# Row-index production for the first node phase's sum gathers: engine assignment and its semaphores

A Trainium2 kernel in raw Bass, reviewed for correctness before it was run.

## The reference

~~~python
import numpy as np
import jax
import jax.numpy as jnp
def _softmax(x, axis=-1):
    return jax.nn.softmax(x, axis=axis)
def _gelu(x):
    return jax.nn.gelu(x, approximate=True)
def _silu(x):
    return jax.nn.silu(x)
def _sigmoid(x):
    return jax.nn.sigmoid(x)
def _layernorm(x, axis=-1, eps=1e-05):
    m = jnp.mean(x, axis=axis, keepdims=True)
    v = jnp.var(x, axis=axis, keepdims=True)
    return (x - m) / jnp.sqrt(v + eps)
def _scatter_add(tgt, idx, src, axis=0):
    return tgt.at[idx].add(src)
def _segment_sum(src, seg, n):
    return jax.ops.segment_sum(src, seg, n)
kernel_name = 'mk_gnn_resnorm_d2_gnn_r8_c75069'
def setup_inputs(seed: int=0):
    np.random.seed(seed)
    _w = jnp.asarray
    def _rec_inputs():
        import jax
        import jax.numpy as jnp
        _gk = jax.random.key(seed)
        x = -0.000202 + 1 * jax.random.normal(jax.random.fold_in(_gk, 1), (6250, 128), jnp.float32)
        src = jax.random.randint(jax.random.fold_in(_gk, 2), (100000,), 0, 6250, jnp.int32)
        dst = jax.random.randint(jax.random.fold_in(_gk, 3), (100000,), 0, 6250, jnp.int32)
        _o = jnp.argsort(dst, stable=True)
        src = src[_o]
        dst = dst[_o]
        edge_weight = jax.random.uniform(jax.random.fold_in(_gk, 13), (100000,), jnp.float32, 0.0, 1)
        return (x, src, dst, edge_weight)
    x, src, dst, edge_weight = _rec_inputs()
    def _L0_gnn_setup():
        import jax, jax.numpy as jnp
        import numpy as np
        N_NODES = 6250
        N_EDGES = 100000
        NODE_DIM = 128
        HIDDEN = 256
        def _glorot(key, shape):
            fan_in, fan_out = (shape[0], shape[1])
            lim = np.sqrt(6.0 / (fan_in + fan_out)).astype(np.float32)
            return jax.random.uniform(key, shape, jnp.float32, -lim, lim)
        key = jax.random.key(seed)
        ks = jax.random.split(key, 12)
        node_features = jax.random.normal(ks[0], (N_NODES, NODE_DIM), jnp.float32)
        edge_index = jax.random.randint(ks[1], (2, N_EDGES), 0, N_NODES, jnp.int64)
        return {'node_features': node_features, 'edge_index': edge_index, 'Wm1': _glorot(ks[2], (2 * NODE_DIM, HIDDEN)), 'bm1': jnp.zeros((HIDDEN,), jnp.float32), 'Wm2': _glorot(ks[3], (HIDDEN, HIDDEN)), 'bm2': jnp.zeros((HIDDEN,), jnp.float32), 'Wm3': _glorot(ks[4], (HIDDEN, NODE_DIM)), 'bm3': jnp.zeros((NODE_DIM,), jnp.float32), 'Wn1': _glorot(ks[5], (2 * NODE_DIM, HIDDEN)), 'bn1': jnp.zeros((HIDDEN,), jnp.float32), 'Wn2': _glorot(ks[6], (HIDDEN, NODE_DIM)), 'bn2': jnp.zeros((NODE_DIM,), jnp.float32)}
    _L0_gnn_all = _L0_gnn_setup()
    _L0_gnn_in = {k: v for k, v in _L0_gnn_all.items() if k in ('Wm1', 'bm1', 'Wm2', 'bm2', 'Wm3', 'bm3', 'Wn1', 'bn1', 'Wn2', 'bn2')}
    del _L0_gnn_all
    def _L1_gnn_setup():
        import jax, jax.numpy as jnp
        import numpy as np
        N_NODES = 6250
        N_EDGES = 100000
        HID = 128
        key = jax.random.key(seed)
        ks = jax.random.split(key, 10)
        s_msg = 1.0 / np.sqrt(2 * HID + 1)
        s_u1 = 1.0 / np.sqrt(2 * HID)
        s_u2 = 1.0 / np.sqrt(HID)
        return {'z': jax.random.normal(ks[0], (N_NODES, HID), dtype=jnp.float32), 'edge_weight': jax.random.uniform(ks[1], (N_EDGES,), dtype=jnp.float32), 'edge_src': jax.random.randint(ks[2], (N_EDGES,), 0, N_NODES), 'edge_dst': jax.random.randint(ks[3], (N_EDGES,), 0, N_NODES), 'Wm': jax.random.normal(ks[4], (2 * HID + 1, HID), dtype=jnp.float32) * s_msg, 'bm': jax.random.normal(ks[5], (HID,), dtype=jnp.float32) * s_msg, 'W1': jax.random.normal(ks[6], (2 * HID, HID), dtype=jnp.float32) * s_u1, 'b1': jax.random.normal(ks[7], (HID,), dtype=jnp.float32) * s_u1, 'W2': jax.random.normal(ks[8], (HID, HID), dtype=jnp.float32) * s_u2, 'b2': jax.random.normal(ks[9], (HID,), dtype=jnp.float32) * s_u2}
    _L1_gnn_all = _L1_gnn_setup()
    _L1_gnn_in = {k: v for k, v in _L1_gnn_all.items() if k in ('Wm', 'bm', 'W1', 'b1', 'W2', 'b2')}
    del _L1_gnn_all
    return {'x': x, 'src': src, 'dst': dst, 'edge_weight': edge_weight, 'L0_gnn_Wm1': _L0_gnn_in['Wm1'], 'L0_gnn_bm1': _L0_gnn_in['bm1'], 'L0_gnn_Wm2': _L0_gnn_in['Wm2'], 'L0_gnn_bm2': _L0_gnn_in['bm2'], 'L0_gnn_Wm3': _L0_gnn_in['Wm3'], 'L0_gnn_bm3': _L0_gnn_in['bm3'], 'L0_gnn_Wn1': _L0_gnn_in['Wn1'], 'L0_gnn_bn1': _L0_gnn_in['bn1'], 'L0_gnn_Wn2': _L0_gnn_in['Wn2'], 'L0_gnn_bn2': _L0_gnn_in['bn2'], 'L1_gnn_Wm': _L1_gnn_in['Wm'], 'L1_gnn_bm': _L1_gnn_in['bm'], 'L1_gnn_W1': _L1_gnn_in['W1'], 'L1_gnn_b1': _L1_gnn_in['b1'], 'L1_gnn_W2': _L1_gnn_in['W2'], 'L1_gnn_b2': _L1_gnn_in['b2']}
def reference(x, src, dst, edge_weight, L0_gnn_Wm1, L0_gnn_bm1, L0_gnn_Wm2, L0_gnn_bm2, L0_gnn_Wm3, L0_gnn_bm3, L0_gnn_Wn1, L0_gnn_bn1, L0_gnn_Wn2, L0_gnn_bn2, L1_gnn_Wm, L1_gnn_bm, L1_gnn_W1, L1_gnn_b1, L1_gnn_W2, L1_gnn_b2):
    import jax
    import jax.numpy as jnp
    def _L0_gnn_ref(node_features, edge_index, Wm1, bm1, Wm2, bm2, Wm3, bm3, Wn1, bn1, Wn2, bn2):
        import jax, jax.numpy as jnp
        import numpy as np
        N_NODES = 6250
        N_EDGES = 100000
        NODE_DIM = 128
        HIDDEN = 256
        def _glorot(key, shape):
            fan_in, fan_out = (shape[0], shape[1])
            lim = np.sqrt(6.0 / (fan_in + fan_out)).astype(np.float32)
            return jax.random.uniform(key, shape, jnp.float32, -lim, lim)
        num_nodes = node_features.shape[0]
        row, col = (edge_index[0], edge_index[1])
        msg_in = jnp.concatenate([node_features[row], node_features[col]], axis=-1)
        h = jax.nn.relu(msg_in @ Wm1 + bm1)
        h = jax.nn.relu(h @ Wm2 + bm2)
        messages = h @ Wm3 + bm3
        agg = jax.ops.segment_sum(messages, col, num_segments=num_nodes)
        count = jax.ops.segment_sum(jnp.ones((messages.shape[0],), messages.dtype), col, num_segments=num_nodes)
        agg = agg / jnp.clip(count, 1.0)[:, None]
        node_in = jnp.concatenate([node_features, agg], axis=-1)
        upd = jax.nn.relu(node_in @ Wn1 + bn1) @ Wn2 + bn2
        return node_features + upd
    def _L1_gnn_ref(z, edge_weight, edge_src, edge_dst, Wm, bm, W1, b1, W2, b2):
        import jax, jax.numpy as jnp
        import numpy as np
        N_NODES = 6250
        N_EDGES = 100000
        HID = 128
        n, H = z.shape
        Wd, Ws, ww = (Wm[:H], Wm[H:2 * H], Wm[2 * H])
        msgs = z[edge_dst] @ Wd + z[edge_src] @ Ws + edge_weight[:, None] * ww[None, :] + bm
        agg = jax.ops.segment_max(msgs, edge_dst, num_segments=n)
        deg = jax.ops.segment_sum(jnp.ones_like(edge_weight), edge_dst, num_segments=n)
        agg = jnp.where(deg[:, None] > 0, agg, jnp.zeros((), dtype=z.dtype))
        W1a, W1b = (W1[:H], W1[H:])
        hidden = jax.nn.relu(z @ W1a + agg @ W1b + b1)
        return hidden @ W2 + b2
    edge_index = jnp.stack([src, dst])
    x = _layernorm(x + _L0_gnn_ref(x, edge_index, L0_gnn_Wm1, L0_gnn_bm1, L0_gnn_Wm2, L0_gnn_bm2, L0_gnn_Wm3, L0_gnn_bm3, L0_gnn_Wn1, L0_gnn_bn1, L0_gnn_Wn2, L0_gnn_bn2), axis=-1)
    x = _layernorm(x + _L1_gnn_ref(x, edge_weight, src, dst, L1_gnn_Wm, L1_gnn_bm, L1_gnn_W1, L1_gnn_b1, L1_gnn_W2, L1_gnn_b2), axis=-1)
    return x
_drawn_inputs = setup_inputs
def setup_inputs(seed=0):
    import zlib
    import numpy as np
    out = dict(_drawn_inputs(seed))
    spreads = {'L0_gnn_bm1': (0.0, 0.8),
     'L0_gnn_bm2': (0.0, 0.414),
     'L0_gnn_bm3': (0.0, 0.41),
     'L0_gnn_bn1': (0.0, 0.1),
     'L0_gnn_bn2': (0.0, 0.1)}
    factors = {'edge_weight': 8.0}
    for name, (base, spread) in spreads.items():
        noise = np.random.default_rng([zlib.crc32(name.encode()), seed]).standard_normal(out[name].shape)
        drawn = base * np.exp(spread * noise) if base else spread * noise
        out[name] = jnp.asarray(drawn.astype(out[name].dtype))
    for name, factor in factors.items():
        out[name] = (out[name] * factor).astype(out[name].dtype)
    return out
~~~

## The kernel before

This version passed the check below.

Parts that the change does not touch are left out, as marked.

~~~python
from contextlib import ExitStack
import numpy as np
import concourse.bass as bass
from concourse import mybir
from concourse.alu_op_type import AluOpType as ALU
F32 = mybir.dt.float32
F32R = mybir.dt.float32r
BF16 = mybir.dt.bfloat16
I32 = mybir.dt.int32
ACT = mybir.ActivationFunctionType
N, E, D, H = 6250, 100000, 128, 256
P = 128
T = 512
G = T // P
U = 4
IT = -(-E // (T * U))
TILES = IT * U
EP = TILES * T
ROWS = EP // P
NB = -(-N // P)
NB += NB % 2
NP = NB * P
FAR = float(NP)
RESTART = -3.0e38
EPS = 1e-5
AHEAD = 2
LATE = sum(1 for _ in range(U + AHEAD, EP // T, U))
WIN = 64
SPAN_ROWS = EP // (2 * T)
# ... lines 30 to 38 left out
def staged(eng, body, stages):
# ... lines 40 to 42 left out
    def pair(j, fixed):
        for u in range(2):
            k = 2 * j + u
            live = [not fixed or 0 <= k - s < NB for s in range(stages)]
            if any(live):
                body(k, u, live)
    for j in range(lead):
        pair(j, True)
    with eng.Fori(lead, full) as j:
        pair(j, False)
    for j in range(full, pairs):
        pair(j, True)
def col(t, i):
    return t[:, bass.ds(i, 1)] if not isinstance(i, int) else t[:, i:i + 1]
def rows(t, i, n=P):
    return t[n * i:n * i + n, :] if isinstance(i, int) else t[bass.ds(i * n, n), :]
def program(nc, d):
    ctx = ExitStack()
    with ctx:
        def sb(name, shape, dt=F32):
            return ctx.enter_context(nc.sbuf_tensor(name, shape, dt))
        def sem(name):
            return ctx.enter_context(nc.semaphore(name))
        def dram(name, shape, dt=F32):
            return nc.dram_tensor(name, shape, dt, kind="Internal").ap()
        a_t = dram("a_t", (NP, H))
        bb_t = dram("bb_t", (NP, 2 * H))
        keep_t, pen_t = dram("keep_t", (EP,), BF16), dram("pen_t", (EP,), BF16)
        rel_t = dram("rel_t", (EP,), BF16)
        scan_t = dram("scan_t", (EP * H // D, D))
        sum_t, max_t = scan_t.rearrange("(e h) f -> e (h f)", h=H // D), scan_t[0:EP, :]
        z_t, p_t = dram("z_t", (NP, D)), dram("p_t", (NP, D))
        diag = sb("diag", [P, 2 * P])
        ident = diag[:, 1:P + 1]
        below = diag[:, 0:P]
        wrap = diag[:, P:2 * P]
        wm1 = sb("wm1", [P, 2 * H])
        wm2 = sb("wm2", [P, 2, H])
        wm2_hi, wm2_lo = sb("wm2_hi", [P, 2, H], F32R), sb("wm2_lo", [P, 2, H], F32R)
        wm3 = sb("wm3", [P, 2, D])
        wn1 = sb("wn1", [P, 2, H])
        wn2 = sb("wn2", [P, 2, D])
        wd_s = sb("wd_s", [P, 2, D])
        ww = sb("ww", [1, D])
        w1 = sb("w1", [P, 2, D])
        w2 = sb("w2", [P, D])
        bm1 = sb("bm1", [P, H])
        bm2 = sb("bm2", [P, 2])
        bn1 = sb("bn1", [P, 2])
        b1 = sb("b1", [P, 1])
        bm3 = sb("bm3", [P, D])
        bn2 = sb("bn2", [P, D])
        bm = sb("bm", [P, D])
        b2 = sb("b2", [P, D])
        eps = sb("eps", [P, 1])
        node = sb("node", [P, NB])
        node_i = sb("node_i", [P, NB], I32)
        in_win, in_high = sb("in_win", [P, 1]), sb("in_high", [P, 1])
        tile_first = sb("tile_first", [1, TILES], I32)
        span = sb("span", [1, 1], I32)
        late = sb("late", [1, 1], I32)
        src = sb("src", [P, ROWS], I32)
        dst = sb("dst", [P, ROWS], I32)
        cnt = sb("cnt", [P, NB + 1])
        last_i, last = sb("last_i", [P, ROWS], I32), sb("last", [P, ROWS])
        tiles_le = sb("tiles_le", [P, NB])
        fine = sb("fine", [P, NB])
        flag = sb("flag", [P, NB])
        rcp = sb("rcp", [P, NB])
        end_f = sb("end_f", [P, NB + 2])
        idx = sb("idx", [P, 2], I32)
        s_turn, s_aggr = sem("pool_turn"), sem("dve_aggr")
        bank = [ctx.enter_context(nc.psum_tensor(f"bank{i}", [P, 512], F32)) for i in range(8)]
        with ExitStack() as sx:
            def tmp(name, shape, dt=F32):
                return sx.enter_context(nc.sbuf_tensor(name, shape, dt))
            W = EP // P
            cur_i, prev_i = tmp("cur_i", [P, W], I32), tmp("prev_i", [P, W], I32)
            cur, prev = tmp("cur", [P, W]), tmp("prev", [P, W])
            keep, pen = tmp("keep", [P, W], BF16), tmp("pen", [P, W], BF16)
            two_i, two = tmp("two_i", [SPAN_ROWS, 2 * T], I32), tmp("two", [SPAN_ROWS, 2 * T])
            rel = tmp("rel", [SPAN_ROWS, 2 * T], BF16)
            tile_last = tmp("tile_last", [1, TILES], I32)
            first_f, tile_last_f = tmp("first_f", [1, TILES]), tmp("tile_last_f", [1, TILES])
            spans, widest = tmp("spans", [1, TILES]), tmp("widest", [1, 1])
            trails, latest, late_f = tmp("trails", [1, LATE]), tmp("latest", [1, 1]), tmp("late_f", [1, 1])
            C, IN = 5, NB // 10
            xb, xt = tmp("xb", [P, 2 * C, D]), tmp("xt", [P, 2, P])
            a_s, b_s = tmp("a_s", [P, 2 * C, H]), tmp("b_s", [P, 2, H])
            bb_s = tmp("bb_s", [P, 2 * C, 2, H], F32R)
            s_diag, s_edges, s_iota, s_wm1, s_bm1, s_w = (sem("p_" + x) for x in "diag edges iota wm1 bm1 w".split())
            s_cast, s_mask, s_rel, s_mask_st, s_span, s_wm2 = (sem("p_" + x) for x in "cast mask rel mask_st span wm2".split())
            s_x = [sem(f"n0_x{h}") for h in range(2)]
            s_ast = [sem(f"n0_ast{h}") for h in range(2)]
            s_bst = [sem(f"n0_bst{h}") for h in range(2)]
            s_xt_ps, s_xt, s_ab_ps, s_a, s_b, s_bh, s_bl = (sem("n0_" + x) for x in "xt_ps xt ab_ps a b bh bl".split())
            block = sx.enter_context(nc.Block())
            def past(i, s, ahead):
                return isinstance(i, int) and i * 2 * C + s + ahead >= NB
            @block.gpsimd
            def _(pool):
                pool.memset(diag[:, :], 0.0).then_inc(s_diag, 1)
                pool.wait_ge(s_diag, 1)
                pool.affine_select(out=diag[:, :], in_=diag[:, :], compare_op=ALU.not_equal, fill=1.0, base=1,
                                   pattern=[[-1, 2 * P]], channel_multiplier=1).then_inc(s_diag, 1)
                pool.iota(node_i[:, :], pattern=[[P, NB]], base=0, channel_multiplier=1).then_inc(s_iota, 1)
                loads = [
                    (cur_i[:, :], d["dst_cur"].rearrange("(p c) -> p c", p=P)),
                    (prev_i[:, :], d["dst_prev"].rearrange("(p c) -> p c", p=P)),
                    (two_i[:, :], d["dst_cur"].rearrange("(p c) -> p c", c=2 * T)),
                    (tile_first[:, :], d["tile_first"]),
                    (tile_last[:, :], d["tile_last"]),
                    (last_i[:, :], d["dst_last"].partition_broadcast(P)),
                ]
                for out, in_ in loads:
                    pool.dma_start(out, in_).then_inc(s_edges, 16)
                weights = [(t[:, :, :], d[name].rearrange("(a p) n -> p a n", p=P)) for name, t in (
                    ("L0_gnn_Wm2", wm2), ("L0_gnn_Wm3", wm3), ("L0_gnn_Wn1", wn1), ("L0_gnn_Wn2", wn2),
                    ("L1_gnn_W1", w1))]
                weights += [(wd_s[:, :, :], d["L1_gnn_Wm"][0:2 * D, :].rearrange("(a p) n -> p a n", p=P)),
                            (ww[:, :], d["L1_gnn_Wm"][2 * D:2 * D + 1, :]), (w2[:, :], d["L1_gnn_W2"]),
                            (src[:, :], d["src"]), (dst[:, :], d["dst"])]
# ... lines 165 to 224 left out
            def _(act):
                def turned(b, s):
                    at_least(act, s_ab_ps, b - 1)
                    act.wait_ge(s_xt_ps, b + 1)
                    act.copy(xt[:, s % 2, :], bank[s % 2][:, 0:P]).then_inc(s_xt, 1)
                def high(b, s):
                    act.wait_ge(s_b, b + 1)
                    act.copy(bb_s[:, s, 0, :], b_s[:, s % 2, :]).then_inc(s_bh, 1)
                turned(0, 0)
                def body(i):
                    for s in range(2 * C):
# ... lines 236 to 240 left out
                        act.wait_ge(s_ab_ps, b + 1)
                        act.copy(a_s[:, s, :], bank[2 + s % 2][:, 0:H]).then_inc(s_a, 1)
                        if s % C == 1:
                            at_least(act, s_bst[s // C], i * 16)
# ... lines 245 to 249 left out
            def _(dve):
                dve.memset(eps[:, :], EPS)
                dve.memset(cnt[:, 0:1], 0.0)
                dve.memset(end_f[:, NB:NB + 2], 0.0)
                dve.wait_ge(s_edges, 6 * 16)
                dve.tensor_copy(cur[:, :], cur_i[:, :])
# ... lines 256 to 264 left out
                for c in range(2):
                    dve.tensor_scalar(rel[:, T * c:T * c + T], two[:, T * c:T * c + T], two[:, T * c:T * c + 1],
                                      None, ALU.subtract).then_inc(s_rel, 1)
                dve.wait_ge(s_mask, 1)
                dve.tensor_scalar(pen[:, :], keep[:, :], -RESTART, RESTART, ALU.mult, ALU.add).then_inc(s_mask, 1)
                def low(b, s):
                    dve.wait_ge(s_bh, b + 1)
# ... lines 272 to 285 left out
                low(NB - 1, 2 * C - 1)
                dve.tensor_scalar(in_high[:, :], node[:, 0:1], float(WIN), float(WIN), ALU.is_ge, ALU.mult).then_inc(s_span, 1)
                dve.tensor_tensor(spans[:, :], tile_last_f[:, :], first_f[:, :], ALU.subtract).then_inc(s_span, 1)
                dve.wait_ge(s_span, 2)
# ... lines 290 to 297 left out
                dve.wait_ge(s_span, 5)
                dve.tensor_scalar(late_f[:, :], latest[:, :], 0.0, None, ALU.max).then_inc(s_span, 1)
                dve.wait_ge(s_span, 6)
                dve.tensor_copy(late[:, :], late_f[:, :])
# ... lines 302 to 305 left out
        with ExitStack() as sx:
            def tmp(name, shape, dt=F32):
                return sx.enter_context(nc.sbuf_tensor(name, shape, dt))
# ... lines 309 to 317 left out
            pre = [bank[0:2], bank[6:8]]
            s_idx = sem("l0_idx")
            s_g = [sem(f"l0_gather{s}") for s in range(U)]
            s_keep = [sem(f"l0_keep{s}") for s in range(U)]
            s_rel = [sem(f"l0_rel{s}") for s in range(U)]
# ... lines 323 to 343 left out
            def _(pool):
                def fetch_row(b):
                    pool.wait_ge(s_row_idx, b + 1)
                    at_least(pool, s_rowf, b)
                    pool.sem_inc(s_turn, 1)
                    pool.indirect_dma_start(row_i[:, :], None, d["dst_rows"], bass.IndirectOffsetOnAxis(
                        ap=row_idx[:, :], axis=0)).then_inc(s_row, 16)
                def gathers(both):
                    def body(i):
                        for s in range(U):
                            if s == 2:
                                fetch_row(i)
                            t = i * U + s
                            pool.wait_ge(s_idx, t + 1)
                            at_least(pool, s_pre, 2 * t - 2 * U + 2)
                            pool.sem_inc(s_turn, 1)
                            for j in range(G):
                                pool.indirect_dma_start(ga[:, s, j, :], None, a_t, bass.IndirectOffsetOnAxis(
                                    ap=ia[:, s, j:j + 1], axis=0)).then_inc(s_g[s], 16)
                                if both:
                                    pool.indirect_dma_start(gb[:, s, j, :], None, bb_t, bass.IndirectOffsetOnAxis(
                                        ap=ib[:, s, j:j + 1], axis=0)).then_inc(s_g[s], 16)
                    return lambda: over(pool, body, IT)
                either(pool, gathers(False), gathers(True))
# ... lines 368 to 370 left out
            def _(sp):
                def window(base, s):
                    for part in range(2):
                        sp.dma_start(win[WIN * part:WIN * part + WIN, s, :].bitcast(F32),
                                     bb_t[bass.ds(base, WIN), H * part:H * part + H]).then_inc(s_win[s], 16)
                def loads(short):
                    def run():
                        for s in range(U):
# ... lines 379 to 400 left out
                    return run
                either(sp, loads(True), loads(False))
                for q in range(2):
                    sp.wait_ge(s_st[q], TILES // 2 * 16)
            @block.tensor
            def _(pe):
# ... lines 407 to 412 left out
                def pre_long(t, s):
                    q = s % 2
                    pe.wait_ge(s_g[s], (t - s) * 32 + 128)
                    for h in range(2):
                        at_least(pe, s_h1, 2 * t - 4 + h + 1)
# ... lines 418 to 420 left out
                def pre_short(t, s):
                    q = s % 2
                    pe.wait_ge(s_sel, t + 1)
                    pe.wait_ge(s_win[s], (t - s) * 8 + 32)
                    pe.wait_ge(s_g[s], (t - s) * 16 + 64)
                    for h in range(2):
                        at_least(pe, s_lo, 2 * t - 4 + h + 1)
# ... lines 428 to 478 left out
            def _(act):
# ... lines 480 to 496 left out
                def copy_out(t, s):
                    q = s % 2
                    at_least(act, s_st[q], ((t - q) // 2 * 16) if isinstance(t, int) else (t - q) * 8)
                    for c in range(2):
                        act.wait_ge(s_out_ps, 2 * t + c + 1)
                        act.copy(rowed[:, q, 2 * c:2 * c + 2, :].rearrange("p j f -> p (j f)"), back[c][:, :]).then_inc(s_out, 1)
                def tiles(relu1):
                    def run():
# ... lines 505 to 518 left out
            def _(dve):
                dve.memset(sc[:, 1, :, T - 1:T], 0.0).then_inc(s_zero, 1)
                for s in range(U):
                    dve.tensor_copy(ia[:, s, :], src[:, G * s:G * s + G])
                    dve.tensor_copy(ib[:, s, :], dst[:, G * s:G * s + G]).then_inc(s_idx, 1)
                dve.wait_ge(s_zero, 1)
                def selection(i, t, s):
                    dve.wait_ge(s_rel[s], i * 16 + 16)
                    at_least(dve, s_pre, 2 * t - 2)
                    dve.tensor_scalar(sel[:, s % 2, :], rel[:, s, :], in_win[:, :], None, ALU.is_equal).then_inc(s_sel, 1)
                def low_part(t, s):
                    q = s % 2
# ... lines 531 to 534 left out
                def scans(t, i, s):
# ... lines 536 to 538 left out
                    for h in range(2):
                        dve.wait_ge(s_h2, 2 * t + h + 1)
                        at_least(dve, s_scan, 2 * t - 2 + h + 1)
                        dve.tensor_tensor_scan(sc[:, q, h, :], keep[:, s, :], h2[:, q, h, :],
                                               sc[:, 1 - q, h, T - 1:T], ALU.mult, ALU.add).then_inc(s_scan, 1)
                def coarse(b):
                    at_least(dve, s_row_idx, b)
                    dve.tensor_scalar(hit[:, :], last[:, :], col(node, b), 0.0, ALU.is_le, ALU.add,
                                      accum_out=col(tiles_le, b)).then_inc(s_coarse, 1)
                    dve.wait_ge(s_coarse, b + 1)
                    at_least(dve, s_row, 16 * b)
                    dve.tensor_scalar(row_idx[:, :], col(tiles_le, b), 1.0, None, ALU.mult).then_inc(s_row_idx, 1)
                def fine_count(b):
                    dve.wait_ge(s_row, 16 * b + 16)
                    at_least(dve, s_fine, b)
                    dve.tensor_copy(row_f[:, :], row_i[:, :]).then_inc(s_rowf, 1)
                    dve.wait_ge(s_rowf, b + 1)
                    dve.tensor_scalar(row_hit[:, :], row_f[:, :], col(node, b), 0.0, ALU.is_le, ALU.add,
                                      accum_out=col(fine, b)).then_inc(s_fine, 1)
                def tiles(short):
                    def run():
# ... lines 560 to 563 left out
                        def body(i):
                            for s in range(U):
# ... lines 566 to 575 left out
                                if not ends(i, s, U):
                                    nxt = (i * U + U + s) * G
                                    dve.tensor_scalar(ia[:, s, :], src[:, bass.ds(nxt, G)], 1.0, None, ALU.mult)
                                    dve.tensor_scalar(ib[:, s, :], dst[:, bass.ds(nxt, G)], 1.0, None, ALU.mult).then_inc(s_idx, 1)
                        over(dve, body, IT)
                    return run
# ... lines 582 to 585 left out
                dve.scalar_tensor_tensor(cnt[:, 1:NB + 1], tiles_le[:, :], float(P), fine[:, :],
                                         ALU.mult, ALU.add).then_inc(s_cnt, 1)
                dve.wait_ge(s_cnt, 1)
                dve.tensor_scalar(end_f[:, 0:NB], cnt[:, 1:NB + 1], 1.0, 0.0, ALU.subtract, ALU.max)
                dve.wait_ge(s_deg_ps, 1)
                dve.tensor_tensor(fine[:, :], cnt[:, 1:NB + 1], bank[0][:, 0:NB], ALU.subtract).then_inc(s_deg, 1)
                dve.wait_ge(s_deg, 1)
                dve.tensor_scalar(flag[:, :], fine[:, :], 1.0, None, ALU.min)
                dve.tensor_scalar(tiles_le[:, :], fine[:, :], 1.0, None, ALU.max).then_inc(s_deg, 1)
                dve.wait_ge(s_deg, 2)
                dve.reciprocal(inverse[:, :], tiles_le[:, :]).then_inc(s_deg, 1)
                dve.wait_ge(s_deg, 3)
                dve.tensor_tensor(rcp[:, :], inverse[:, :], flag[:, :], ALU.mult)
        with ExitStack() as sx:
            def tmp(name, shape, dt=F32):
                return sx.enter_context(nc.sbuf_tensor(name, shape, dt))
# ... lines 602 to 612 left out
            zt, pr = tmp("zt", [P, 2, P]), tmp("pr", [P, 2, D])
            s_idx = sem("n1_idx")
            s_g = [sem(f"n1_gather{q}") for q in range(2)]
            s_xa = [sem(f"n1_xa{q}") for q in range(2)]
            s_xr = [sem(f"n1_xr{q}") for q in range(2)]
            s_zst = [sem(f"n1_zst{q}") for q in range(2)]
            s_pst = [sem(f"n1_pst{q}") for q in range(2)]
            (s_ht_ps, s_ht, s_m_ps, s_bf, s_agg, s_at_ps, s_at, s_h_ps, s_hn, s_u_ps, s_y1, s_y, s_st6, s_mv,
             s_sd, s_rs, s_z, s_zt_ps, s_zt, s_p_ps, s_p) = (sem("n1_" + x) for x in (
                 "ht_ps ht m_ps bf agg at_ps at h_ps hn u_ps y1 y st6 mv sd rs z zt_ps zt p_ps p").split())
            def loads(b, q, each=16):
                return each * ((b - q) // 2 + 1) if isinstance(b, int) else (each // 2) * (b - q) + each
            block = sx.enter_context(nc.Block())
            S = 8
            @block.gpsimd
            def _(pool):
                def step(k, u, live):
                    if live[0]:
                        pool.wait_ge(s_idx, k + 1)
                        at_least(pool, s_ht_ps, k - 1)
                        pool.sem_inc(s_turn, 1)
                        pool.indirect_dma_start(hg[:, u, :], None, sum_t, bass.IndirectOffsetOnAxis(
                            ap=idx[:, u:u + 1], axis=0)).then_inc(s_g[u], 16)
                staged(pool, step, 1)
            @block.sync
            def _(sp):
                def step(k, u, live):
                    v = 1 - u
                    if live[1]:
                        b = k - 1
                        r = rows(d["x"], b)
                        at_least(sp, s_at_ps, b - 1)
                        sp.dma_start(xa[:, v, :], r).then_inc(s_xa[v], 16)
                    if live[3]:
                        b = k - 3
                        r = rows(d["x"], b)
                        at_least(sp, s_y1, b - 1)
                        sp.dma_start(xr[:, v, :], r).then_inc(s_xr[v], 16)
                    if live[6]:
                        b = k - 6
                        r = rows(z_t, b)
                        sp.wait_ge(s_z, b + 1)
                        sp.dma_start(r, z[:, u, :]).then_inc(s_zst[u], 16)
                    if live[8]:
                        b = k - 8
                        r = rows(p_t, b)
# ... lines 659 to 665 left out
            def _(pe):
                def step(k, u, live):
                    v = 1 - u
                    if live[0]:
                        pe.wait_ge(s_g[u], loads(k, u))
                        at_least(pe, s_ht, k)
                        for h in range(2):
                            last = pe.transpose(bank[0][:, P * h:P * h + P], hg[:, u, P * h:P * h + P], ident)
                        last.then_inc(s_ht_ps, 1)
                    if live[1]:
                        b = k - 1
                        pe.wait_ge(s_ht, b + 1)
                        at_least(pe, s_agg, b)
                        for h in range(2):
                            last = pe.matmul(bank[1][:, 0:D], ht[:, v, P * h:P * h + P], wm3[:, h, :],
                                             start=(h == 0), stop=(h == 1))
                        last.then_inc(s_m_ps, 1)
                    if live[2]:
                        b = k - 2
                        pe.wait_ge(s_agg, b + 1)
                        pe.wait_ge(s_xa[u], loads(b, u))
                        at_least(pe, s_at, b)
                        pe.transpose(bank[2][:, 0:P], xa[:, u, :], ident)
                        pe.transpose(bank[2][:, P:2 * P], agg[:, u, :], ident).then_inc(s_at_ps, 1)
                    if live[3]:
                        b = k - 3
                        pe.wait_ge(s_at, b + 1)
                        at_least(pe, s_hn, 2 * b)
                        for m in range(2):
                            for h in range(2):
                                last = pe.matmul(bank[3][:, P * m:P * m + P], wn1[:, h, P * m:P * m + P],
                                                 at[:, v, P * h:P * h + P], start=(m == 0 and h == 0), stop=(m == 1 and h == 1))
                        last.then_inc(s_h_ps, 1)
                    if live[4]:
                        b = k - 4
                        pe.wait_ge(s_hn, 2 * b + 2)
                        at_least(pe, s_y, b)
                        for h in range(2):
                            last = pe.matmul(bank[4][:, 0:D], hn[:, u, P * h:P * h + P], wn2[:, h, :],
                                             start=(h == 0), stop=(h == 1))
                        last.then_inc(s_u_ps, 1)
                    if live[6]:
                        b = k - 6
                        pe.wait_ge(s_z, b + 1)
                        at_least(pe, s_zt, b)
                        pe.transpose(bank[5][:, 0:P], z[:, u, :], ident).then_inc(s_zt_ps, 1)
                    if live[7]:
                        b = k - 7
                        pe.wait_ge(s_zt, b + 1)
                        at_least(pe, s_p, b)
                        pe.matmul(bank[6][:, 0:D], zt[:, v, :], wd_s[:, 1, :], start=True, stop=True).then_inc(s_p_ps, 1)
                staged(pe, step, S)
            @block.scalar
            def _(act):
                def step(k, u, live):
                    v = 1 - u
                    if live[0]:
                        act.wait_ge(s_ht_ps, k + 1)
                        at_least(act, s_m_ps, k - 1)
                        act.copy(ht[:, u, :], bank[0][:, 0:H]).then_inc(s_ht, 1)
                    if live[2]:
                        b = k - 2
                        act.wait_ge(s_at_ps, b + 1)
                        at_least(act, s_h_ps, b - 1)
                        act.copy(at[:, u, :], bank[2][:, 0:2 * D]).then_inc(s_at, 1)
                    if live[3]:
                        b = k - 3
                        act.wait_ge(s_h_ps, b + 1)
                        at_least(act, s_u_ps, b - 1)
                        for m in range(2):
                            act.activation(hn[:, v, P * m:P * m + P], bank[3][:, P * m:P * m + P], ACT.Relu,
                                           bias=bn1[:, m:m + 1]).then_inc(s_hn, 1)
                    if live[5]:
                        b = k - 5
                        act.wait_ge(s_mv, b + 1)
                        at_least(act, s_rs, b - 1)
                        act.activation(sd[:, v:v + 1], mv[:, v, 1:2], ACT.Sqrt, bias=eps[:, :]).then_inc(s_sd, 1)
                    if live[6]:
                        b = k - 6
                        act.wait_ge(s_zt_ps, b + 1)
                        at_least(act, s_p_ps, b - 1)
                        act.copy(zt[:, u, :], bank[5][:, 0:P]).then_inc(s_zt, 1)
                    if live[7]:
                        b = k - 7
                        act.wait_ge(s_p_ps, b + 1)
                        at_least(act, s_pst[v], loads(b, v) - 16)
                        act.copy(pr[:, v, :], bank[6][:, 0:D]).then_inc(s_p, 1)
                staged(act, step, S)
            @block.vector
            def _(dve):
                def step(k, u, live):
                    v = 1 - u
                    if live[0]:
                        dve.wait_ge(s_g[u], loads(k, u))
                        dve.tensor_scalar(idx[:, u:u + 1], col(end_f, k + 2), 1.0, None, ALU.mult).then_inc(s_idx, 1)
                    if live[2]:
                        b = k - 2
                        at_least(dve, s_agg, b - 1)
                        dve.tensor_scalar(bf[:, u, :], bm3[:, :], col(flag, b), None, ALU.mult).then_inc(s_bf, 1)
                        dve.wait_ge(s_m_ps, b + 1)
                        dve.wait_ge(s_bf, b + 1)
                        at_least(dve, s_at_ps, b - 1)
                        dve.scalar_tensor_tensor(agg[:, u, :], bank[1][:, 0:D], col(rcp, b), bf[:, u, :],
                                                 ALU.mult, ALU.add).then_inc(s_agg, 1)
                    if live[5]:
                        b = k - 5
                        dve.wait_ge(s_xr[v], loads(b, v))
                        at_least(dve, s_y, b - 1)
                        dve.scalar_tensor_tensor(y1[:, v, :], xr[:, v, :], 2.0, bn2[:, :], ALU.mult, ALU.add).then_inc(s_y1, 1)
                        dve.wait_ge(s_u_ps, b + 1)
                        dve.wait_ge(s_y1, b + 1)
                        at_least(dve, s_z, b - 1)
                        dve.tensor_tensor(y[:, v, :], bank[4][:, 0:D], y1[:, v, :], ALU.add).then_inc(s_y, 1)
                        dve.wait_ge(s_y, b + 1)
                        dve.bn_stats(st6[:, v, :], y[:, v, :]).then_inc(s_st6, 1)
                        dve.wait_ge(s_st6, b + 1)
                        at_least(dve, s_sd, b - 1)
                        dve.sem_inc(s_aggr, 1)
                        dve.bn_aggr(mv[:, v, :], st6[:, v, :]).then_inc(s_mv, 1)
                    if live[6]:
                        b = k - 6
                        dve.wait_ge(s_sd, b + 1)
                        dve.reciprocal(rs[:, u:u + 1], sd[:, u:u + 1]).then_inc(s_rs, 1)
                        dve.wait_ge(s_rs, b + 1)
                        at_least(dve, s_zst[u], loads(b, u) - 16)
                        at_least(dve, s_zt_ps, b - 1)
                        dve.tensor_scalar(z[:, u, :], y[:, u, :], mv[:, u, 0:1], rs[:, u:u + 1],
                                          ALU.subtract, ALU.mult).then_inc(s_z, 1)
                for u in range(2):
                    dve.tensor_scalar(idx[:, u:u + 1], end_f[:, u:u + 1], 1.0, None, ALU.mult).then_inc(s_idx, 1)
                staged(dve, step, S)
        with ExitStack() as sx:
            def tmp(name, shape, dt=F32):
                return sx.enter_context(nc.sbuf_tensor(name, shape, dt))
            ia = tmp("ia1", [P, U, G], I32)
            gp = tmp("gp", [P, U, G, D])
            pen = tmp("pen1", [P, U, T], BF16)
            wt = tmp("wt", [1, U, T])
            sc = tmp("sc1", [P, 2, T])
            rowed = tmp("rowed1", [P, 2, G, D])
            s_idx = sem("l1_idx")
            s_g = [sem(f"l1_gather{s}") for s in range(U)]
            s_pen = [sem(f"l1_pen{s}") for s in range(U)]
            s_wt = [sem(f"l1_wt{s}") for s in range(U)]
            s_st = [sem(f"l1_store{s}") for s in range(2)]
# ... lines 811 to 824 left out
            OLDEST = 4
            PEEL = OLDEST + 1
# ... lines 827 to 854 left out
            def _(pool):
                def step(i, s, tiles, blocks):
                    t = i * U + s
                    if blocks and s == 1 and due(i, 3):
# ... lines 859 to 862 left out
                        at_least(pool, s_m1, k)
                        pool.sem_inc(s_turn, 1)
                        pool.indirect_dma_start(mg[:, :], None, max_t, bass.IndirectOffsetOnAxis(
                            ap=idx[:, 0:1], axis=0)).then_inc(s_mg, 16)
                    if tiles:
                        pool.wait_ge(s_idx, t + 1)
                        at_least(pool, s_pre, t - U + 1)
                        pool.sem_inc(s_turn, 1)
                        for j in range(G):
                            pool.indirect_dma_start(gp[:, s, j, :], None, p_t, bass.IndirectOffsetOnAxis(
                                ap=ia[:, s, j:j + 1], axis=0)).then_inc(s_g[s], 16)
                layer(pool, step)
            @block.sync
# ... lines 876 to 907 left out
            def _(pe):
                def message(t, s):
# ... lines 910 to 912 left out
                    pe.matmul(pre[q][:, :], ww[:, :], wt[:, s, :], start=True, stop=False)
                    pe.wait_ge(s_g[s], (t - s) * 16 + 64)
                    for j in range(G):
                        last = pe.matmul(pre[q][:, P * j:P * j + P], gp[:, s, j, :], ident, is_transpose=True,
# ... lines 917 to 963 left out
            def _(act):
                def step(i, s, tiles, blocks):
# ... lines 966 to 971 left out
                    if blocks and s == 2 and due(i, 3):
                        k = i - 3
                        act.wait_ge(s_at_ps, k + 1)
                        at_least(act, s_h_ps, k)
                        act.copy(at[:, :], b_turn[:, P:2 * P]).then_inc(s_at, 1)
                    if blocks and s == 3 and due(i, 3):
                        k = i - 3
# ... lines 979 to 981 left out
                    if blocks and s == 3 and due(i, 2):
                        k = i - 2
                        act.wait_ge(s_zt_ps, k + 1)
                        at_least(act, s_q_ps, 2 * k)
                        act.copy(zt[:, :], b_turn[:, 0:P]).then_inc(s_zt, 1)
                    if tiles:
                        act.wait_ge(s_out_ps, t + 1)
                        at_least(act, s_st[q], ((t - q) // 2 * 16) if isinstance(t, int) else (t - q) * 8)
                        act.copy(rowed[:, q, :, :].rearrange("p j f -> p (j f)"), back[q][:, :]).then_inc(s_out, 1)
                layer(act, step)
            @block.vector
            def _(dve):
                dve.memset(sc[:, 1, T - 1:T], 0.0).then_inc(s_zero, 1)
                for s in range(U):
                    dve.tensor_copy(ia[:, s, :], src[:, G * s:G * s + G]).then_inc(s_idx, 1)
                dve.wait_ge(s_zero, 1)
                def step(i, s, tiles, blocks):
                    t, q = i * U + s, s % 2
                    if tiles:
# ... lines 1001 to 1006 left out
                        if not final(i):
                            dve.tensor_scalar(ia[:, s, :], src[:, bass.ds((i * U + U + s) * G, G)], 1.0, None, ALU.mult).then_inc(s_idx, 1)
                    if blocks and s == 0 and due(i, 3):
                        k = i - 3
# ... lines 1011 to 1018 left out
                        at_least(dve, s_at_ps, k)
                        dve.tensor_scalar(agg[:, :], m2[:, :], col(flag, k), None, ALU.mult).then_inc(s_agg, 1)
                    if blocks and s == 1 and due(i, 4):
                        k = i - 4
# ... lines 1023 to 1025 left out
                        at_least(dve, s_ost, k * 16)
                        dve.tensor_scalar(o[:, :], y[:, :], mv[:, 0:1], rs[:, :], ALU.subtract, ALU.mult).then_inc(s_o, 1)
                    if blocks and s == 3 and due(i, 3):
                        k = i - 3
# ... lines 1030 to 1035 left out
                        dve.wait_ge(s_st6, k + 1)
                        dve.sem_inc(s_aggr, 1)
                        dve.bn_aggr(mv[:, :], st6[:, :]).then_inc(s_mv, 1)
                    if blocks and s == 3 and due(i, 2):
# ... lines 1040 to 1043 left out
                    if blocks and s == 3 and due(i, 1):
                        k = i - 1
                        at_least(dve, s_mg, k * 16)
                        dve.tensor_scalar(idx[:, 0:1], col(end_f, k), 1.0, None, ALU.mult).then_inc(s_last, 1)
                layer(dve, step)
WEIGHTS = ["L0_gnn_Wm1", "L0_gnn_bm1", "L0_gnn_Wm2", "L0_gnn_bm2", "L0_gnn_Wm3", "L0_gnn_bm3", "L0_gnn_Wn1",
           "L0_gnn_bn1", "L0_gnn_Wn2", "L0_gnn_bn2", "L1_gnn_Wm", "L1_gnn_bm", "L1_gnn_W1", "L1_gnn_b1",
           "L1_gnn_W2", "L1_gnn_b2"]
def kernel(**inputs):
# ... lines 1053 to 1084 left out
    for name, a in arrays.items():
        feed[f"in_{name}"] = a
        d[name] = nc.dram_tensor(f"in_{name}", a.shape, _mybir.dt.from_np(a.dtype), kind="ExternalInput").ap()
    d["out"] = nc.dram_tensor("out_rows", (NP, D), F32, kind="ExternalOutput").ap()
# ... lines 1089 to 1092 left out
~~~

## The change

In the first layer's node phase, the row numbers that drive the `sum_t` gathers are refreshed two blocks ahead. The change moves that refresh from VectorE to ScalarE. It sits right after the copy of the transposed gather `ht`, whose wait already shows that the previous gather on the slot has landed. VectorE is the busier engine in this phase, so it loses one wait and one small instruction per block. The first two row numbers are still seeded by VectorE before the loop.

~~~diff
--- before.py
+++ after.py
@@ -110,9 +110,9 @@
         flag = sb("flag", [P, NB])
         rcp = sb("rcp", [P, NB])
         end_f = sb("end_f", [P, NB + 2])
         idx = sb("idx", [P, 2], I32)
-        s_turn, s_aggr = sem("pool_turn"), sem("dve_aggr")
+        s_turn, s_aggr, s_act_turn = sem("pool_turn"), sem("dve_aggr"), sem("act_turn")
         bank = [ctx.enter_context(nc.psum_tensor(f"bank{i}", [P, 512], F32)) for i in range(8)]
         with ExitStack() as sx:
             def tmp(name, shape, dt=F32):
                 return sx.enter_context(nc.sbuf_tensor(name, shape, dt))
@@ -722,8 +722,10 @@
                     if live[0]:
                         act.wait_ge(s_ht_ps, k + 1)
                         at_least(act, s_m_ps, k - 1)
                         act.copy(ht[:, u, :], bank[0][:, 0:H]).then_inc(s_ht, 1)
+                        act.sem_inc(s_act_turn, 1)
+                        act.copy(idx[:, u:u + 1], col(end_f, k + 2)).then_inc(s_idx, 1)
                     if live[2]:
                         b = k - 2
                         act.wait_ge(s_at_ps, b + 1)
                         at_least(act, s_h_ps, b - 1)
@@ -754,11 +756,8 @@
             @block.vector
             def _(dve):
                 def step(k, u, live):
                     v = 1 - u
-                    if live[0]:
-                        dve.wait_ge(s_g[u], loads(k, u))
-                        dve.tensor_scalar(idx[:, u:u + 1], col(end_f, k + 2), 1.0, None, ALU.mult).then_inc(s_idx, 1)
                     if live[2]:
                         b = k - 2
                         at_least(dve, s_agg, b - 1)
                         dve.tensor_scalar(bf[:, u, :], bm3[:, :], col(flag, b), None, ALU.mult).then_inc(s_bf, 1)
~~~

## The check

The check is the build for the chip, then a run in the instruction-level simulator with its race detector on. The run must end, and the outputs must be finite and agree with the reference within bounds. The ways it can end:

A. it passes
B. a data race: two accesses to the same memory (SBUF, PSUM or DRAM) that nothing orders, a PSUM bank conflict among them
C. a semaphore race: a wait that different increments can meet, or an increment or clear that is not ordered with a wait and can change what the wait sees
D. deadlock or hang: instructions wait on each other for ever, whether the build finds the cycle, the simulator stops, or the run times out
E. NaN or inf turns up in an output or on the way
F. wrong values: finite, but they differ from the reference by more than the check allows
G. a read of memory that was never written or still holds another tile's data, or an access out of bounds
H. the build refuses the kernel: no space, an operand or instruction that the hardware rules do not allow, or a check of the builder such as low-precision accumulation
I. the chip stops the program with an error

## The review, before the run

**Slot reuse of `idx[:, u]`.** Gather k reads `idx[:, u]`. ScalarE overwrites that column for block k+2 after `act.wait_ge(s_ht_ps, k + 1)`. PE raises `s_ht_ps` for block k only after `pe.wait_ge(s_g[u], loads(k, u))`, so gather k has completed. The old direct wait on `s_g[u]` is replaced by a sound chain, and there is no write-after-read hazard.

**Who raises `s_idx`.** Before the change every increment came from VectorE: two in the prelude, then one per block. Now the prelude loop, `dve.tensor_scalar(idx[:, u:u + 1], end_f[:, u:u + 1], ...).then_inc(s_idx, 1)`, raises it twice from VectorE. `act.copy(idx[:, u:u + 1], col(end_f, k + 2)).then_inc(s_idx, 1)` raises it once per block from ScalarE. The only consumer is `pool.wait_ge(s_idx, k + 1)`.

The first increments, call them V0 and V1 from VectorE and A0, A1 from ScalarE, order as follows:
- Pool k=0 waits for 1. Only V0 can supply that, because A0 depends on gather 0.
- Gather 0 leads to `s_g[0]`, the PE transpose, `s_ht_ps` = 1, and then A0. Nothing on this path waits for V1.
- Pool k=1 waits for 2. V0 + V1 meets it, and so does V0 + A0.

V1 and A0 are on different engines with no ordering between them. The Trainium skill's architecture overview describes the engines as independent instruction streams that meet only at semaphores, so V1 being issued early is not an order.

If A0 counts as the second increment, gather 1 may read `idx[:, 1]` before VectorE wrote it. Then A1 could supply the 3 for Pool k=2 as well, so the ambiguity carries forward. In a normal run V1 lands long before A0, because a whole gather lies between, and the values would be right. A race detector that works on ordering rather than arrival time should still object.

No other wait closes this. ScalarE's step 0 waits only on `s_ht_ps` and the vacuous `at_least(act, s_m_ps, -1)`. PE's step 0 waits only on `s_g[0]` and `s_ht` at 0. VectorE never reports V1 through any other semaphore before A0. `s_act_turn` is raised and never waited on, so it orders nothing.

**Totals.** `s_idx` ends at 2 + NB and Pool's largest wait is NB, so there is no shortfall.

**Deadlock.** Pool k+2 needs ScalarE's step k. PE step k+2 needs that gather, and ScalarE step k needs only PE and VectorE work and the sync engine's `p_t` stores, all from step k or earlier. The refresh is issued before the later stages of the step. No cycle found.

**Bounds.** `k + 2` reaches NB + 1 and `end_f` has NB + 2 columns, with the last two zeroed. Safe.

**Cross-block data.** `end_f` is written by VectorE in the previous block and read by ScalarE in this one. Other tensors cross blocks the same way (`bn1`, `eps`). Safe.

**Numerics.** `end_f` holds whole numbers near 100,000 at most. The skill's ScalarE page gives FP32 internal compute, so a Copy to int32 is exact for these.

**Removed VectorE wait.** Nothing else on VectorE in this phase touches `hg` or `s_g`. The reuse of `agg`, `bf`, `y1`, `y`, `mv` and `z` keeps its own waits. Safe.

**Build.** An int32 `[P, 1]` output with a dynamic source column is ordinary. The operands are in SBUF and one more semaphore is small.

The place that deserves the least trust is Pool's second wait on `s_idx`, at value 2.

Chances: A 21%, B 9%, C 62%, D 2%, E 1%, F 2%, G 1%, H 2%, I 0%.

Forecast: C

## The result

The version failed with a semaphore race.

~~~text
SemaphoreRace: Activation (I-5147) increments semaphore 165:n1_idx from 2 to 3 and is not ordered after Pool (I-4526)'s wait for it >= 2, which can be met by DVE (I-5430) (incremented it to 2) and also by this update: on hardware the wait may pass after either.
~~~

## The repair

A later version passed the same check. Against the failing version:

~~~diff
--- before.py
+++ after.py
@@ -746,18 +746,20 @@
                         b = k - 6
                         act.wait_ge(s_zt_ps, b + 1)
                         at_least(act, s_p_ps, b - 1)
                         act.copy(zt[:, u, :], bank[5][:, 0:P]).then_inc(s_zt, 1)
                     if live[7]:
                         b = k - 7
                         act.wait_ge(s_p_ps, b + 1)
                         at_least(act, s_pst[v], loads(b, v) - 16)
                         act.copy(pr[:, v, :], bank[6][:, 0:D]).then_inc(s_p, 1)
+                for u in range(2):
+                    act.copy(idx[:, u:u + 1], end_f[:, u:u + 1]).then_inc(s_idx, 1)
                 staged(act, step, S)
             @block.vector
             def _(dve):
                 def step(k, u, live):
                     v = 1 - u
                     if live[2]:
                         b = k - 2
                         at_least(dve, s_agg, b - 1)
                         dve.tensor_scalar(bf[:, u, :], bm3[:, :], col(flag, b), None, ALU.mult).then_inc(s_bf, 1)
@@ -784,20 +786,18 @@
                     if live[6]:
                         b = k - 6
                         dve.wait_ge(s_sd, b + 1)
                         dve.reciprocal(rs[:, u:u + 1], sd[:, u:u + 1]).then_inc(s_rs, 1)
                         dve.wait_ge(s_rs, b + 1)
                         at_least(dve, s_zst[u], loads(b, u) - 16)
                         at_least(dve, s_zt_ps, b - 1)
                         dve.tensor_scalar(z[:, u, :], y[:, u, :], mv[:, u, 0:1], rs[:, u:u + 1],
                                           ALU.subtract, ALU.mult).then_inc(s_z, 1)
-                for u in range(2):
-                    dve.tensor_scalar(idx[:, u:u + 1], end_f[:, u:u + 1], 1.0, None, ALU.mult).then_inc(s_idx, 1)
                 staged(dve, step, S)
         with ExitStack() as sx:
             def tmp(name, shape, dt=F32):
                 return sx.enter_context(nc.sbuf_tensor(name, shape, dt))
             ia = tmp("ia1", [P, U, G], I32)
             gp = tmp("gp", [P, U, G, D])
             pen = tmp("pen1", [P, U, T], BF16)
             wt = tmp("wt", [1, U, T])
             sc = tmp("sc1", [P, 2, T])
~~~

## Which parts matter

Each of these was run through the same check:

- only the part of the repair at lines 755 to 755 (from `staged(act, step, S)`) of the failing version: failed with a data race ("RaceCondition: Single-core race (core 0) / WRITE(idx) without proper synchronization with prior op WRITE(idx) which is Activation instruction #1327, but this WRITE is only synchronized with Activation instructions through #1326. / Prior Instruction I-5144 : ACT TensorCopy out=[dt.int32@idx_set:[[2, 128], [1, 1]]] in=[dt.float32@end_f_set:[[52, 128], [1, 1]]]  update:S[n1_idx]++1")
- only the part of the repair at lines 793 to 794 (from `for u in range(2):`) of the failing version: deadlocked ("DeadlockException: Deadlock detected! / simulate(): machine quiescent with 10 timeline(s) still parked — deadlock: /   core 0 I-4521: parked on SemWait { wait: SyncWait { sync_type: semaphore, id: 165, ant_name: Some("n1_idx"), wait_mode: sem_ge_imm, wait_value: Some(1), wait_reg: None }, receive_overhead_ns: 8 }")

## Why

The fault is that `s_idx` has two raisers in this phase, with nothing ordering one after the other.

VectorE still raises it twice before its loop, in `dve.tensor_scalar(idx[:, u:u + 1], end_f[:, u:u + 1], 1.0, None, ALU.mult).then_inc(s_idx, 1)`. Call these V0 and V1. The change makes ScalarE raise it once per block, in `act.copy(idx[:, u:u + 1], col(end_f, k + 2)).then_inc(s_idx, 1)`. Call these A0, A1 and so on. Pool waits by count alone, in `pool.wait_ge(s_idx, k + 1)`.

In the simulated run V0 made the count 1. I-5430 on DVE made it 2, so it is V1. I-5147 on Activation took it from 2 to 3, so it is A0. I-4526 waits for 2, which is `k + 1` at k = 1.

A0 stands behind `act.wait_ge(s_ht_ps, k + 1)` with k = 0. PE raises `s_ht_ps` after `pe.wait_ge(s_g[u], loads(k, u))`, and `s_g[0]` is raised by gather 0. Gather 0 needs a count of only 1, which V0 supplies. So A0 is ordered after V0 but not after V1.

A0 is also not ordered after Pool's wait at k = 1. Gather 0 can complete before Pool reaches that wait. The count of 2 can therefore be V0 + V1 or V0 + A0, and the tool names exactly this pair. With V0 + A0, gather 1 could read `idx[:, 1]` before V1 has written it.

Before the change all the increments came from VectorE in its program order. The count n then always meant the n-th index write.

The repair has two parts:
- It adds `act.copy(idx[:, u:u + 1], end_f[:, u:u + 1]).then_inc(s_idx, 1)` before `staged(act, step, S)`.
- It removes the seed loop from VectorE.

Now ScalarE alone raises `s_idx`, in the order seed 0, seed 1, A0, A1. Value k + 1 again means that the write for gather k is done. This is a cure, because the second meaning of the count no longer exists. Rewriting each column is also ordered: A0 follows seed 0 through gather 0 and `s_ht_ps`, and A1 follows seed 1 through gather 1.

The part runs show that both halves are needed. With only the added ScalarE seeds, both engines write both columns, and the run fails with a data race on `idx`. The prior write is an ACT copy, I-5144. The message does not print the other write. The VectorE seed loop is the likely one, since it writes the same columns and waits for nothing from ScalarE.

With only the removal, the run deadlocks. In Pool's code, `pool.wait_ge(s_idx, k + 1)` comes before the gather that raises `s_g[u]`. In ScalarE's code, `act.wait_ge(s_ht_ps, k + 1)` comes before the copy that raises `s_idx`. At k = 0 Pool waits for the first increment, and ScalarE, the only raiser left, waits for PE. PE waits for gather 0, which Pool has not issued. The parked wait for value 1 on `n1_idx` is that one.

The removed VectorE wait on `s_g[u]` is not the fault, since the `s_ht_ps` chain already covers it. `s_act_turn` is raised and never waited on. The repair leaves it in place, so it is no part of the cure.

The evidence does not settle whether keeping VectorE's seeds and making ScalarE wait for V1 before A0 would also pass. That was not run.

## On a chip

The harm is possible in principle: the tool says that on hardware the wait may pass after either update, and gather 1 would then use an index not yet written. It needs VectorE to stall between two adjacent small seed instructions for the whole of gather 0, two PE transposes and two ScalarE copies, while the Trainium skill's DMA page puts about 2 µs of fixed cost on a single DMA. By the code and that page the wrong order looks improbable, and no chip run is shown.

## The review in hindsight

The review chose the right letter and named the exact wait. The deciding step was to list the increments in order and ask, for each early value, which engines could supply it: "V0 + V1 meets it, and so does V0 + A0". It then closed the way out by following ScalarE's and PE's waits and finding that nothing reports V1 before A0. The tool's message repeats this pair.

One remark is right but needs a limit: "Then A1 could supply the 3 for Pool k=2 as well, so the ambiguity carries forward." The count is ambiguous there, but V0 + A0 + A1 already contains A0, the write that gather 2 needs. In general a count of k + 1 with k of 2 or more includes at least k − 1 ScalarE increments, so A(k−2) is among them. As a count problem the missing write is therefore confined to gather 1, though a very late V1 could still overwrite A1's value.

The findings that the `s_ht_ps` chain protects slot reuse and that ScalarE can write the int32 indices fit the repaired version, which keeps both and passes.

## What to carry to other kernels

When the producer of a counted semaphore moves to another engine, move its prelude increments too, or show an order between the last old increment and the first new one. For each early wait value, list every increment that can make up the count; a total that comes out right says nothing about which write it stands for. Move the seeds whole: in the part runs, adding them on the new engine without removing the old ones gave a data race, and removing the old ones without adding new ones gave a deadlock.
